# A change to a kernel

A Trainium2 kernel in raw Bass. Each change is traced through the code before it is run; then its result is given, and at the end why.

## The inputs

From the reference program:

~~~python
kernel_name = 'mk_adj_preln_d2_adj_r2_c76716'
_drawn_inputs = setup_inputs
def setup_inputs(seed: int=0):
    np.random.seed(seed)
    _w = jnp.asarray
    def _rec_inputs():
        import jax
        import jax.numpy as jnp
        _gk = jax.random.key(seed)
        x = -0.000929 + 1 * jax.random.normal(jax.random.fold_in(_gk, 1), (4096, 128), jnp.float32)
        _a = jax.random.bernoulli(jax.random.fold_in(_gk, 2), 0.00195312, (4096, 4096))
        _a = jnp.logical_or(_a, jnp.swapaxes(_a, -1, -2))
        _a = jnp.logical_or(_a, jnp.eye(4096, dtype=bool))
        adj = _a.astype(jnp.int32)
        return (x, adj)
    x, adj = _rec_inputs()
    def _L0_gnn_setup():
        import jax, jax.numpy as jnp
        import numpy as np
        from jax import lax
        N = 4096
        D = 128
        CHUNK = 128
        key = jax.random.key(seed)
        k1, k2 = jax.random.split(key)
        x = jax.random.normal(k1, (N, D), dtype=jnp.float32)
        adj = jax.random.randint(k2, (N, N), 0, 2, dtype=jnp.int32)
        return {'x': x, 'adj': adj}
    _L0_gnn_all = _L0_gnn_setup()
    _L0_gnn_in = {k: v for k, v in _L0_gnn_all.items() if k in ()}
    del _L0_gnn_all
    def _L1_gnn_setup():
        import jax, jax.numpy as jnp
        import numpy as np
        N = 4096
        D_IN = 128
        D_OUT = 128
        ALPHA = 0.2
        NEG = -9000000000000000.0
        key = jax.random.key(seed)
        k1, k2, k3, k4 = jax.random.split(key, 4)
        input = jax.random.normal(k1, (N, D_IN), dtype=jnp.float32)
        adj = jax.random.randint(k2, (N, N), 0, 2, dtype=jnp.int32)
        lim_w = 1.414 * np.sqrt(6.0 / (D_IN + D_OUT))
        W = jax.random.uniform(k3, (D_IN, D_OUT), jnp.float32, -lim_w, lim_w)
        lim_a = 1.414 * np.sqrt(6.0 / (2 * D_OUT + 1))
        a = jax.random.uniform(k4, (2 * D_OUT, 1), jnp.float32, -lim_a, lim_a)
        return {'input': input, 'adj': adj, 'W': W, 'a': a}
    _L1_gnn_all = _L1_gnn_setup()
    _L1_gnn_in = {k: v for k, v in _L1_gnn_all.items() if k in ('W', 'a')}
    del _L1_gnn_all
    return {'x': x, 'adj': adj, 'L1_gnn_W': _L1_gnn_in['W'], 'L1_gnn_a': _L1_gnn_in['a']}
def setup_inputs(seed=0):
    import zlib
    import numpy as np
    out = dict(_drawn_inputs(seed))
    spreads = {}
    factors = {}
    for name, (base, spread) in spreads.items():
        noise = np.random.default_rng([zlib.crc32(name.encode()), seed]).standard_normal(out[name].shape)
        drawn = base * np.exp(spread * noise) if base else spread * noise
        out[name] = jnp.asarray(drawn.astype(out[name].dtype))
    for name, factor in factors.items():
        out[name] = (out[name] * factor).astype(out[name].dtype)
    return out
~~~

## The kernel

This version passes the check below. Parts that the changes do not touch are left out, as marked.

~~~python
import math
import concourse.bass as bass
from concourse import mybir
from contextlib import ExitStack
F32, F16, I32, U16 = mybir.dt.float32, mybir.dt.float16, mybir.dt.int32, mybir.dt.uint16
ALU, ACT, AX = mybir.AluOpType, mybir.ActivationFunctionType, mybir.AxisListType
P = 128
N = 4096
D = 128
C = N // P
TI = 512
TILES = N // TI
ROWS = TI // P
PAIR = 2
STEPS = C // PAIR
UNIT = 4
UNITS = STEPS // UNIT
UCOLS = UNIT * PAIR * P
W = PAIR * TI
MARK = 1024.0
HSCALE = 4096.0
QUAD = 4
SUBSETS = 1 << QUAD
GROUPS = C // QUAD
WORDS = GROUPS * P
SLOTS = 8
FETCHES = 6
NG = 4
MID = 64.5
EPS = 1e-5
FAR = 2.0 ** 93
ALPHA = 0.2
TINY = 1e-18
STEEP_LOG = 32.0
STEEP = math.exp(STEEP_LOG)
def gnn_two_layers(nc, x, adj, w, a, out):
    ctx = ExitStack()
    with ctx:
        def sb(name, shape, dt, at=None):
            return (at or ctx).enter_context(nc.sbuf_tensor(name, shape, dt))
# ... lines 41 to 45 left out
        edge_units = nc.dram_tensor("edge_units", (TILES * UNITS * P, UNIT * W), F16).ap()
        subset_max = nc.dram_tensor("subset_max", (SUBSETS * WORDS, D), F32).ap()
        w_in, x1_in = ctx.enter_context(nc.semaphore("w_in")), ctx.enter_context(nc.semaphore("x1_in"))
# ... lines 49 to 51 left out
        with ExitStack() as maxima:
# ... lines 53 to 55 left out
            with ExitStack() as layer0:
# ... lines 57 to 60 left out
                layers(nc, adj, x_rows, w, a, edge_units, subset_max, out_rows, w_sb, a12, w_in, x1, x1_in, h_hi, h_lo, ident_h, ident32, order_w, bit_w, word,
                       best, left, found)
def wait_apart(eng, sem, value, passed):
    eng.wait_ge(sem, value)
    eng.sem_inc(passed, 1)
def layers(nc, adj, x_rows, w, a, edge_units, subset_max, out_rows, w_sb, a12, w_in, hs, x1_in, h_hi, h_lo, ident_h, ident32, order_w, bit_w, word,
           best, left, found):
    ctx = ExitStack()
    with ctx:
        sb = lambda name, shape, dt: ctx.enter_context(nc.sbuf_tensor(name, shape, dt))
        ps = lambda name, shape, dt: ctx.enter_context(nc.psum_tensor(name, shape, dt))
        sem = lambda name: ctx.enter_context(nc.semaphore(name))
        PAIRS = TILES * STEPS
        LAG = 6
        RESTS = 6
        KEEP = 2
        KEPT = 3
        STAGES = 4
        LOADS = PAIRS // KEEP
        AHEAD = 4
        KCOLS = KEEP * PAIR * P
        stage = sb("stage", [P, STAGES, ROWS, KCOLS], I32)
        ones_h = sb("ones_h", [P, P], F16)
        edge_t = sb("edge_t", [P, KEPT * KEEP, W], F16)
        depth = sb("depth", [P, 4, W], F16)
        first = sb("first", [P, 4, W], F16)
        second = sb("second", [P, 4, W], F16)
        rest = sb("rest", [P, RESTS, W], F16)
        acc = sb("acc", [P, 2, W], F32)
        keys = sb("keys", [P, 2, ROWS, WORDS], F32)
        tops = sb("tops", [P, C, SLOTS], I32)
        neg = sb("neg", [P, 1], F32)
        mid = sb("mid", [P, 1], F32)
        ones = sb("ones", [P, P], F32)
        over = sb("over", [P, 2], F32)
        std_eps = sb("std_eps", [P, C + 2], F32)
        curves_sb = sb("curves_sb", [P, 2 * C + 7], F32)
        redo_flag = sb("redo_flag", [1, 1], I32)
        pick_ps = [ps(f"pick_ps{i}", [P, W], F32) for i in range(2)]
        order_ps = ps("order_ps", [P, W], F32)
        late_ps = ps("late_ps", [P, W], F32)
        flip_ps, key_ps = late_ps[:, 0:TI].bitcast(F16), late_ps[:, TI:W]
        HALF = C // 2
        EIGHTH = C // 8
        QUARTER = C // 4
        xs = best.rearrange("p (c d) -> p c d", d=D)
        lent = found.rearrange("p n s d -> p (n s d)")
        word_i = lent[:, 0:WORDS].bitcast(I32).rearrange("p (g w) -> p g w", g=GROUPS)
        diff_i, diff = lent[:, WORDS:WORDS + P].bitcast(I32), lent[:, WORDS + P:WORDS + 2 * P]
        x_stats = lent[:, WORDS + 2 * P:WORDS + 2 * P + 6 * C].rearrange("p (c s) -> p c s", s=6)
        x_mom = lent[:, WORDS + 4 * P:WORDS + 4 * P + 2 * C].rearrange("p (c s) -> p c s", s=2)
        x_std, x_rstd, x_eps = lent[:, WORDS + 5 * P:WORDS + 5 * P + C], lent[:, WORDS + 6 * P:WORDS + 6 * P + C], lent[:, WORDS + 7 * P:WORDS + 7 * P + 1]
        x_in = [sem(f"x_in{i}") for i in range(4)]
        iotas, x_var, x_root, x_step = sem("iotas"), sem("x_var"), sem("x_root"), sem("x_step")
        hs_ready, hi_ready, lo_ready = sem("hs_ready"), sem("hi_ready"), sem("lo_ready")
        lo_first = sem("lo_first")
        landed = [sem(f"landed{i}") for i in range(STAGES)]
        kept = [sem(f"kept{i}") for i in range(KEPT)]
        consts_made = sem("consts_made")
        flipped, edge_ready, ordered = sem("flipped"), sem("edge_ready"), sem("ordered")
        first_ready, depth_ready, second_ready, rest_ready = sem("first_ready"), sem("depth_ready"), sem("second_ready"), sem("rest_ready")
        picked, raised = sem("picked"), sem("raised")
        digested, keyed, folded = sem("digested"), sem("keyed"), sem("folded")
        topped, halved, reduced = sem("topped"), sem("halved"), sem("reduced")
        gathered = [[sem(f"gathered{i}_{k}") for k in range(2)] for i in range(NG)]
        chained, cleared = sem("subset_joined"), sem("subset_cleared")
        saved = [sem(f"saved{i}") for i in range(4)]
        saved_one = sem("saved_one")
        over_ready = sem("over_ready")
        again_go, again_in, again_sel, again_pick, again_max = (sem("again_" + e) for e in ("go", "in", "sel", "pick", "max"))
        apart_pe, apart_dve, apart_sp = (sem("apart_" + e) for e in ("pe", "dve", "sp"))
        anew_x, anew_rows, anew_mom, anew_std, anew_scaled, anew_h, anew_col, anew_moved, anew_step = (
            sem("anew_" + e) for e in ("x", "rows", "mom", "std", "scaled", "h", "col", "moved", "step"))
        CHAINS = ((3, 1, 2), (7, 3, 4), (15, 7, 8), (11, 3, 8), (5, 1, 4), (13, 5, 8), (6, 2, 4), (14, 6, 8), (9, 1, 8), (10, 2, 8), (12, 4, 8))
        SINGLES = {1: 0, 2: 1, 4: 2, 8: 3}
        subset_rows = subset_max.rearrange("(m p g) d -> m p g d", p=P, g=GROUPS)
        one_of = lambda b: hs.rearrange("p (g b) d -> p b g d", b=QUAD)[:, b, :, :]
        spare = lambda i: keys[:, 1, i, :].rearrange("p (g d) -> p g d", d=D)
        slot_of = {m: i % 4 for i, (m, _, _) in enumerate(CHAINS)}
        many_of = lambda m: one_of(SINGLES[m]) if m in SINGLES else spare(slot_of[m])
        GR = C // ROWS
        LAST = GR - 1
        PARTS = ((0, 1), (1, 2), (2, 4), (4, 6), (6, LAST), (LAST, GR))
        TRIO = 3
        ORDER = [(q, c) for lo, hi in ((0, 2),) + PARTS[2:] for q in range(TRIO) for c in range(lo * ROWS, hi * ROWS)]
        ORDER += [(q, c) for q in range(TRIO, TILES) for c in range(C)]
        PLACE = {at: n for n, at in enumerate(ORDER)}
        ENDS = [PLACE[q, C - 1] for q in range(TILES)]
        LOADED = list(dict.fromkeys(q * UNITS + c // (UNIT * PAIR) for q, c in ORDER))
        UNIT_AT = {m: k for k, m in enumerate(LOADED)}
        UNIT_END = [max(n for n, (q, c) in enumerate(ORDER) if q * UNITS + c // (UNIT * PAIR) == m) for m in LOADED]
        HALVED = (PAIRS - 1 - STEPS - 2 - LAG) // QUAD + 1
        EDGES = 4
        WEIGHTS = 6
        ALL = TILES * C
        PER = UNIT * PAIR
# ... lines 157 to 166 left out
        def carve(cols):
            marks[0] += cols
            return room[:, marks[0] - cols:marks[0]]
# ... lines 170 to 178 left out
        APART = TI // 2
        THIRD = 136
# ... lines 181 to 215 left out
        with nc.Block() as block:
            @block.sync
            def _(sp):
                def load(n):
                    q, u = n // (STEPS // KEEP), n % (STEPS // KEEP)
                    sp.dma_start(stage[:, n % STAGES, :, :],
                                 adj[q * TI:(q + 1) * TI, u * KCOLS:(u + 1) * KCOLS].rearrange("(r p) j -> p r j", p=P)).then_inc(landed[n % STAGES], 16)
                def keep(n):
                    at, m = n % KEPT * KEEP, n * KEEP // UNIT
                    to = n * KEEP % UNIT * W
                    sp.wait_ge(edge_ready, (n + 1) * KEEP)
                    sp.dma_start(edge_units[m * P:(m + 1) * P, to:to + KEEP * W],
                                 edge_t[:, at:at + KEEP, :].rearrange("p s n -> p (s n)")).then_inc(kept[n % KEPT], 16)
# ... lines 229 to 246 left out
                for m in range(EDGES):
                    sp.wait_ge(flipped, (LOADS - STAGES + m + 1) * KEEP)
                    at = LOADED[m]
                    sp.dma_start(units[:, m, :], edge_units[at * P:(at + 1) * P, :]).then_inc(edge_in[m], 16)
# ... lines 251 to 262 left out
                with sp.If(redo > 0):
                    sp.dma_start(hs[:, :, :], x_rows).then_inc(anew_x, 16)
                    with sp.Fori(0, TILES) as q:
                        with sp.Fori(0, UNITS) as u:
                            with sp.Fori(0, UNIT * PAIR) as k:
                                wait_apart(sp, again_go, (q * UNITS + u) * (UNIT * PAIR) + k + 1, apart_sp)
                                sp.dma_start(edge_t[:, 0, 0:TI], edge_units[bass.ds((q * UNITS + u) * P, P), bass.ds(k * TI, TI)]).then_inc(again_in, 16)
                    with sp.Fori(0, C) as r:
                        wait_apart(sp, redo_go, r + 1, passed_sp)
# ... lines 272 to 277 left out
            def _(pool):
                pool.iota(diff_i, pattern=[[1, P]], base=0, channel_multiplier=-1).then_inc(iotas, 1)
                pool.iota(word_i, pattern=[[1, GROUPS], [GROUPS, P]], base=0, channel_multiplier=0).then_inc(iotas, 1)
                pool.wait_ge(hs_ready, 4)
                for i in range(2, 8):
                    pool.wait_ge(hi_ready, i // 2 + 1)
                    part = slice(i * EIGHTH, (i + 1) * EIGHTH)
                    nc.gpsimd.tensor_tensor(h_lo[:, part, :], hs[:, part, :], h_hi[:, part, :], ALU.subtract).then_inc(lo_ready, 1)
                pool.wait_ge(hs_ready, 4)
                for m, b in SINGLES.items():
                    nc.gpsimd.dma_start(subset_rows[m], one_of(b)).then_inc(saved_one, 16)
                for i, (m, part, bit) in enumerate(CHAINS):
                    pool.wait_ge(chained, i + 1)
                    nc.gpsimd.dma_start(subset_rows[m], spare(i % 4)).then_inc(saved[i % 4], 16)
                pool.wait_ge(saved[3], 32)
                nc.gpsimd.memset(spare(3), 0.0).then_inc(cleared, 1)
                pool.wait_ge(cleared, 1)
                nc.gpsimd.dma_start(subset_rows[0], spare(3)).then_inc(saved[3], 16)
                pool.wait_ge(saved_one, 64)
                for i in range(4):
                    pool.wait_ge(saved[i], 48)
                for n in range(C):
                    if n == LAST * ROWS - 2:
                        pool.wait_ge(folded, LAST)
                        pool.wait_ge(w_in, 48)
                        nc.gpsimd.tensor_scalar(a_wide[:, D:2 * D], ones[:, :], a12[:, 0:1], None, ALU.mult).then_inc(wide_made, 1)
                        nc.gpsimd.tensor_scalar(a_wide[:, 0:D], ones[:, :], a12[:, 1:2], None, ALU.mult).then_inc(wide_made, 1)
                    pool.wait_ge(topped, n + 1)
                    if n >= NG:
                        pool.wait_ge(reduced, n - NG + 1)
                    for s in range(FETCHES):
                        if n < LAST * ROWS - 1:
                            pool.wait_ge(raised, 2 * (STEPS + 2 + QUAD * n) + 4 + s)
                        else:
                            b, t = (n, s - 2) if s >= 2 else (n - 1, FETCHES + s - 2)
                            pool.wait_ge(gathered[b % NG][t % 2], 16 * (FETCHES // 2 * (b // NG) + t // 2 + 1))
                        nc.gpsimd.indirect_dma_start(found[:, n % NG, s, :], None, subset_max,
                                                     bass.IndirectOffsetOnAxis(tops[:, n, s:s + 1], 0)).then_inc(gathered[n % NG][s % 2], 16)
                def cut(q):
                    if q >= 2:
                        pool.wait_ge(stored[q % 2], 16 * (q // 2))
                    pool.wait_ge(normed, (q + 1) * ROWS)
                    al, ll = att[:, q % 2, :, :], low[:, q % 2, :, :]
                    nc.gpsimd.tensor_scalar(ll, al, 0.0, None, ALU.min).then_inc(low_made, 1)
                    nc.gpsimd.tensor_scalar(al, al, 0.0, -1.0, ALU.max, ALU.add).then_inc(kept_made, 1)
                    pool.wait_ge(kept_made, q + 1)
                    nc.gpsimd.tensor_tensor(al, al, x1[:, q * ROWS:(q + 1) * ROWS, :], ALU.add).then_inc(summed_up, 1)
                    pool.wait_ge(summed_up, q + 1)
                    pool.wait_ge(low_exp, q + 1)
                    nc.gpsimd.tensor_tensor(ll, ll, al, ALU.add).then_inc(finished, 1)
                    pool.wait_ge(finished, q + 1)
                    nc.gpsimd.dma_start(out_rows[:, q * ROWS:(q + 1) * ROWS, :], ll).then_inc(stored[q % 2], 16)
                for q in range(TILES - 1):
                    cut(q)
            @block.scalar
            def _(act):
                def edges(g):
                    act.wait_ge(flipped, g + 1)
                    n = g // KEEP
                    if g % KEEP == 0 and n >= KEPT:
                        act.wait_ge(kept[n % KEPT], 16 * (n // KEPT))
                    nc.scalar.activation(edge_t[:, g % (KEPT * KEEP), :], flip_ps[:, :].bitcast(U16), ACT.Sign).then_inc(edge_ready, 1)
                def select(g):
                    act.wait_ge(ordered, g + 1)
                    if g >= 4:
                        act.wait_ge(picked, 2 * g - 7)
                        act.wait_ge(second_ready, g // 2 - 1)
                        act.wait_ge(rest_ready, g // 2 - 1)
                    nc.scalar.activation(first[:, g % 4, :], order_ps[:, :], ACT.Relu, scale=-1.0, bias=neg[:, :]).then_inc(first_ready, 1)
                    nc.scalar.activation(depth[:, g % 4, :], order_ps[:, :], ACT.Abs, bias=mid[:, :]).then_inc(depth_ready, 1)
                def key(n):
                    q, g = n // GROUPS, n % GROUPS
                    if n == GROUPS:
                        for i in range(4):
                            act.wait_ge(saved[i], 48)
                    if g == 0 and q >= 2:
                        act.wait_ge(topped, ROWS * (q - 1))
                    act.wait_ge(digested, 2 * n + 2)
                    nc.scalar.activation(keys[:, q % 2, :, g * P:(g + 1) * P], key_ps[:, :].rearrange("p (r w) -> p r w", w=P), ACT.Copy).then_inc(keyed, 1)
                def spread(i):
                    half = slice(i * HALF, (i + 1) * HALF)
                    act.wait_ge(x_var, i + 1)
                    nc.scalar.activation(x_std[:, half], x_mom[:, half, 1], ACT.Sqrt, bias=x_eps).then_inc(x_root, 1)
                def high(i):
                    part = slice(i * QUARTER, (i + 1) * QUARTER)
                    act.wait_ge(hs_ready, i + 1)
                    nc.scalar.activation(h_hi[:, part, :], hs[:, part, :], ACT.Copy).then_inc(hi_ready, 1)
                def move(g):
                    act.wait_ge(col_put, g + 1)
                    nc.scalar.activation(group(h_t, g), col_ps(g)[:, :], ACT.Copy).then_inc(col_took, 1)
                def root(i):
                    lo, hi = PARTS[i]
                    act.wait_ge(mom_made, i + 1)
                    nc.scalar.activation(std[:, lo * ROWS:hi * ROWS], mom[:, lo * ROWS:hi * ROWS, 1], ACT.Sqrt, bias=eps[:, :]).then_inc(std_made, 1)
                def normalise(i):
                    lo, hi = PARTS[i]
                    act.wait_ge(scaled, i + 1)
                    for g in range(lo, hi):
                        for c in range(g * ROWS, (g + 1) * ROWS):
                            nc.scalar.activation(h[:, c, :], x1[:, c, :], ACT.Relu, scale=rstd[:, c:c + 1], bias=shift[:, c:c + 1]).then_inc(h_made, 1)
                        if g > lo:
                            move(g - 1)
# ... lines 380 to 385 left out
                select(0)
                high(1)
                edges(2)
                select(1)
                edges(3)
                select(2)
                high(2)
                high(3)
                for g in range(PAIRS):
                    if g % 2 == 0 and g >= 4:
                        key(g // 2 - 2)
                    if g + 3 < PAIRS:
                        select(g + 3)
                    if g + AHEAD < PAIRS:
                        edges(g + AHEAD)
                    if g == PAIRS - 4:
                        act.wait_ge(small_put, 1)
                        nc.scalar.activation(w_t[:, :], wt_ps, ACT.Copy).then_inc(small_took, 1)
                    if g == PAIRS - 3:
                        act.wait_ge(small_put, 2)
                        nc.scalar.activation(w_sb[:, D:D + 1], wa_ps[:, 0:1], ACT.Copy).then_inc(small_took, 1)
                        nc.scalar.activation(wa[:, :], wa_ps, ACT.Copy).then_inc(small_took, 1)
                    if g == PAIRS - 2:
                        root(0)
# ... lines 410 to 414 left out
                def curve(g):
                    act.wait_ge(wh_put, g + 1)
                    nc.scalar.activation(slope[:, g * ROWS:(g + 1) * ROWS], t_of(g), ACT.Exp, scale=1.0 - ALPHA, bias=shifts[:, 0:1])
                    nc.scalar.activation(gain[:, g * ROWS:(g + 1) * ROWS], t_of(g), ACT.Exp, scale=ALPHA, bias=shifts[:, 1:2]).then_inc(curves, 1)
                    nc.scalar.activation(wh[:, g * ROWS:(g + 1) * ROWS, D], t_of(g), ACT.Exp, scale=ALPHA, bias=shifts[:, 1:2]).then_inc(wh_last, 1)
                def bound(q):
                    if q >= 4:
                        act.wait_ge(made, ENDS[q - 4] + 1)
                    act.wait_ge(source_put, q + 1)
                    nc.scalar.activation(limit[:, q % 4, :], source_ps(q)[:, :], ACT.Exp, scale=ALPHA - 1.0, bias=shifts[:, 0:1]).then_inc(limited, 1)
                def gather_wh(g):
                    act.wait_ge(curves, g + 1)
                    for c in range(g * ROWS, (g + 1) * ROWS):
                        nc.scalar.activation(wh[:, c, 0:D], wh_of(g, c % ROWS), ACT.Copy, scale=gain[:, c:c + 1]).then_inc(wh_made, 1)
                def norm(q):
                    act.wait_ge(rden_made, q + 1)
                    if q >= 2:
                        act.wait_ge(finished, q - 1)
                    for b in range(ROWS):
                        r = q * ROWS + b
                        nc.scalar.activation(att[:, q % 2, b, :], out_ps(q, b)[:, 0:D], ACT.Copy, scale=rden[:, r:r + 1]).then_inc(normed, 1)
                    if q == TILES - 1:
                        act.wait_ge(last_low, 1)
                    else:
                        act.wait_ge(low_made, q + 1)
                    nc.scalar.activation(low[:, q % 2, :, :], low[:, q % 2, :, :], ACT.Exp).then_inc(low_exp, 1)
# ... lines 441 to 469 left out
                with act.If(redo > 0):
                    act.wait_ge(anew_mom, 1)
                    nc.scalar.activation(std, mom[:, :, 1], ACT.Sqrt, bias=eps[:, :]).then_inc(anew_std, 1)
                    act.wait_ge(anew_scaled, 1)
                    for c in range(C):
                        nc.scalar.activation(h[:, c, :], x1[:, c, :], ACT.Relu, scale=rstd[:, c:c + 1], bias=shift[:, c:c + 1]).then_inc(anew_h, 1)
                    for g in range(GR):
                        act.wait_ge(anew_col, g + 1)
                        nc.scalar.activation(group(h_t, g), banks[g][:, :], ACT.Copy).then_inc(anew_moved, 1)
                    for g in range(GR):
                        act.wait_ge(redo_put, 10 + g)
                        nc.scalar.activation(wh[:, g * ROWS:(g + 1) * ROWS, 0:D], banks[g][:, :].rearrange("p (c d) -> p c d", d=D), ACT.Copy).then_inc(redo_wh, 1)
                    with act.Fori(0, C) as r:
                        wait_apart(act, redo_shift, r + 1, passed_act)
                        nc.scalar.activation(score, score, ACT.Exp, bias=top[:, 1:2]).then_inc(redo_exp, 1)
                        wait_apart(act, redo_low, r + 1, passed_act)
                        nc.scalar.activation(low[:, 0, 0, :], low[:, 0, 0, :], ACT.Exp).then_inc(redo_lexp, 1)
                act.end_ifs()
            @block.tensor
            def _(pe):
                def flip(g):
# ... lines 491 to 495 left out
                    if g >= 1:
                        pe.wait_ge(edge_ready, g)
                    for c in range(PAIR):
                        for r in range(ROWS):
# ... lines 500 to 503 left out
                def rank(g):
                    pe.wait_ge(edge_ready, g + 1)
                    if g >= 1:
                        pe.wait_ge(depth_ready, g)
                    for c in range(PAIR):
                        last = nc.tensor.matmul(order_ps[:, c * TI:(c + 1) * TI], order_w[:, :], edge_t[:, g % (KEPT * KEEP), c * TI:(c + 1) * TI],
                                                start=True, stop=True)
                    last.then_inc(ordered, 1)
                def pick(g, k):
                    p = g % STEPS
                    if k == 0:
                        pe.wait_ge(first_ready, g + 1)
                        if g < STEPS // 4:
                            pe.wait_ge(lo_first, 1)
                        elif g < STEPS:
                            pe.wait_ge(lo_ready, g * PAIR // EIGHTH - 1)
                    else:
                        pe.wait_ge(second_ready, g // 2 + 1)
                    if g >= 1:
                        pe.wait_ge(raised, 2 * (g - 1) + k + 1)
                    s = first[:, g % 4, :] if k == 0 else second[:, g % 4, :]
                    for c in range(PAIR):
                        for part, half_h in enumerate((h_hi, h_lo)):
                            last = nc.tensor.matmul(pick_ps[k][:, c * TI:(c + 1) * TI], half_h[:, p * PAIR + c, :],
                                                    s[:, c * TI:(c + 1) * TI], start=part == 0, stop=part == 1)
                    last.then_inc(picked, 1)
                def digest(n, half):
                    if half == 0:
                        pe.wait_ge(rest_ready, n + 1)
                        if n >= 1:
                            pe.wait_ge(keyed, n)
                        nc.tensor.matmul(key_ps[:, :], ones_h[0:1, :], word[0:1, n % GROUPS:n % GROUPS + 1, :].broadcast_to((1, ROWS, P)), start=True, stop=False)
                    for r in range(half * ROWS // 2, (half + 1) * ROWS // 2):
                        for b in range(QUAD):
                            g, c = 2 * n + b // PAIR, b % PAIR
                            last = nc.tensor.matmul(key_ps[:, r * P:(r + 1) * P], rest[:, g % RESTS, c * TI + r * P:c * TI + (r + 1) * P],
                                                    bit_w[:, b, :], start=False, stop=r == ROWS - 1 and b == QUAD - 1)
                    last.then_inc(digested, 1)
                def rows(g):
                    if g == 0:
                        pe.wait_ge(depth_ready, PAIRS)
                        pe.wait_ge(folded, 2)
                    elif g == 2:
                        pe.wait_ge(folded, 4)
                        pe.wait_ge(raised, 2 * PAIRS - 1)
                    elif g == 4:
                        pe.wait_ge(col_took, 4)
                    elif g == 5:
                        pe.wait_ge(limited, 3)
                    elif g == 6:
                        pe.wait_ge(col_took, 5)
                    elif g == LAST:
                        pe.wait_ge(folded, TILES)
                        pe.wait_ge(joined, LAST)
                    for c in range(ROWS):
# ... lines 559 to 568 left out
                        pe.wait_ge(joined, 6)
                    else:
                        pe.wait_ge(col_took, g)
                    pe.wait_ge(h_made, (g + 1) * ROWS)
                    for c in range(ROWS):
                        last = nc.tensor.transpose(col_ps(g)[:, c * P:(c + 1) * P], h[:, g * ROWS + c, :], ident32[:, :])
                    last.then_inc(col_put, 1)
                def sources(q):
                    if q == 0:
                        pe.wait_ge(raised, 2 * PAIRS)
                    elif q == 1:
                        pe.wait_ge(limited, 1)
                    elif q == 3:
                        pe.wait_ge(col_took, GR)
                    elif q == 4:
                        pe.wait_ge(joined, GR)
                    elif q > 4:
                        pe.wait_ge(limited, q - 1)
                    if q < TRIO:
                        pe.wait_ge(col_took, q + 1)
                    nc.tensor.matmul(source_ps(q)[:, :], wa[:, D:2 * D], group(h_t, q), start=True, stop=True).then_inc(source_put, 1)
                def project(g):
# ... lines 591 to 594 left out
                    elif g == 1:
                        pe.wait_ge(keyed, PAIRS // 2)
                    else:
                        pe.wait_ge(wh_made, g * ROWS)
# ... lines 599 to 630 left out
                for g in range(PAIRS):
# ... lines 632 to 636 left out
                    if g == PAIRS - 4:
                        pe.wait_ge(edge_ready, PAIRS)
                        pe.wait_ge(w_in, 48)
                        nc.tensor.transpose(wt_ps, w_sb[:, 0:D], ident32[:, :]).then_inc(small_put, 1)
# ... lines 641 to 688 left out
                with pe.If(redo > 0):
# ... lines 690 to 709 left out
                    for g in range(8):
                        nc.tensor.matmul(banks[g][:, :], wa[:, 0:D], h_t[:, g * TI:(g + 1) * TI], start=True, stop=True).then_inc(redo_put, 1)
                    pe.wait_ge(redo_took, 1)
                    for c in range(C):
# ... lines 714 to 735 left out
            def _(dve):
                V = nc.vector
                def chain(i):
                    m, part, bit = CHAINS[i]
                    if i >= 4:
                        dve.wait_ge(saved[i % 4], 16 * (i // 4))
                    if i:
                        dve.wait_ge(chained, i)
                    V.tensor_tensor(spare(i % 4), many_of(part), one_of(SINGLES[bit]), ALU.max).then_inc(chained, 1)
                def seconds(m):
                    at = 2 * m % 4
                    dve.wait_ge(depth_ready, 2 * m + 2)
                    if m >= 2:
                        dve.wait_ge(picked, 4 * (m - 1))
                    V.tensor_scalar(second[:, at:at + 2, :], depth[:, at:at + 2, :], MID - 1, None, ALU.is_equal).then_inc(second_ready, 1)
                def rests(m):
                    at, to = 2 * m % 4, 2 * m % RESTS
                    if 2 * m >= RESTS:
                        dve.wait_ge(digested, 2 * (m - RESTS // 2 + 1))
                    V.tensor_scalar(rest[:, to:to + 2, :], depth[:, at:at + 2, :], MID - 1.5, None, ALU.is_lt).then_inc(rest_ready, 1)
                def take(g, k):
                    q, p = g // STEPS, g % STEPS
                    dve.wait_ge(picked, 2 * g + k + 1)
                    if p == 0 and k == 0:
                        if q >= 2:
                            dve.wait_ge(folded, q - 1)
                        V.tensor_scalar(acc[:, q % 2, :], pick_ps[k][:, :], 0.0, None, ALU.max).then_inc(raised, 1)
                    else:
                        dve.wait_ge(raised, 2 * g + k)
                        V.tensor_tensor(acc[:, q % 2, :], pick_ps[k][:, :], acc[:, q % 2, :], ALU.max).then_inc(raised, 1)
                def fold(q):
                    dve.wait_ge(raised, 2 * (q + 1) * STEPS)
                    V.tensor_tensor(best[:, q * TI:(q + 1) * TI], acc[:, q % 2, 0:TI], acc[:, q % 2, TI:W], ALU.max).then_inc(folded, 1)
                def search(n):
                    dve.wait_ge(keyed, (n // ROWS + 1) * GROUPS)
                    V.max(tops[:, n, :], keys[:, n // ROWS % 2, n % ROWS, :]).then_inc(topped, 1)
                def halve(n, i):
                    low, high = ((0, 3), (3, 6)) if i == 0 else ((0, 1), (1, 2)) if i == 1 else ((0, 1), (2, 3))
                    if i == 0:
                        for k in range(2):
                            dve.wait_ge(gathered[n % NG][k], 16 * FETCHES // 2 * (n // NG + 1))
                    else:
                        dve.wait_ge(halved, 2 * n + i)
                    low, high = found[:, n % NG, low[0]:low[1], :], found[:, n % NG, high[0]:high[1], :]
                    if i < 2:
                        V.tensor_tensor(low, low, high, ALU.max).then_inc(halved, 1)
                    else:
                        V.tensor_tensor(left[:, n:n + 1, :], low, high, ALU.max).then_inc(reduced, 1)
                steps = [0]
                def follow(ins):
                    steps[0] += 1
                    ins.then_inc(x_step, 1)
                    dve.wait_ge(x_step, steps[0])
                def x_stat(i):
                    for k in range(2 * i, 2 * i + 2):
                        dve.wait_ge(x_in[k], 16)
                        for c in range(k * QUARTER, (k + 1) * QUARTER):
                            last = V.bn_stats(x_stats[:, c, :], xs[:, c, :])
                    follow(last)
                def x_moments(i):
                    for c in range(i * HALF, (i + 1) * HALF):
                        last = V.bn_aggr(x_mom[:, c, :], x_stats[:, c, :])
                    last.then_inc(x_var, 1)
# ... lines 799 to 807 left out
                    for k in range(2 * i, 2 * i + 2):
                        if k == 3:
                            dve.wait_ge(hi_ready, 1)
                            V.tensor_tensor(h_lo[:, 0:QUARTER, :], hs[:, 0:QUARTER, :], h_hi[:, 0:QUARTER, :], ALU.subtract).then_inc(lo_first, 1)
                        for c in range(k * QUARTER, (k + 1) * QUARTER):
                            last = V.tensor_scalar(hs[:, c, :], xs[:, c, :], x_mom[:, c, 0:1], x_rstd[:, c:c + 1], ALU.subtract, ALU.mult)
                        last.then_inc(hs_ready, 1)
                V.memset(x_eps, EPS)
                V.memset(eps[:, :], EPS)
                V.memset(neg[:, :], 1.0 - MARK)
                V.memset(mid[:, :], MARK - MID)
                V.memset(ones[:, :], 1.0)
                V.memset(ones_h[:, :], 1.0)
                dve.wait_ge(iotas, 1)
                follow(V.tensor_copy(diff, diff_i))
                V.tensor_scalar(ident_h[:, :], diff, 0.0, None, ALU.is_equal)
                follow(V.tensor_scalar(ident32[:, :], diff, 0.0, -MARK, ALU.is_equal, ALU.mult))
                follow(V.scalar_tensor_tensor(out=order_w[:, :], in0=diff, scalar=0.0, in1=ident32[:, :], op0=ALU.is_gt, op1=ALU.add))
                V.tensor_scalar(ident32[:, :], diff, 0.0, None, ALU.is_equal)
                for b in range(QUAD):
# ... lines 828 to 838 left out
                def link(ins):
                    count[0] += 1
                    ins.then_inc(step, 1)
                    dve.wait_ge(step, count[0])
                def merge(g):
                    dve.wait_ge(rows_put, g + 1)
                    dve.wait_ge(reduced, (g + 1) * ROWS)
                    lg = left[:, g * ROWS:(g + 1) * ROWS, :].rearrange("p c d -> p (c d)")
                    V.tensor_tensor(lg, row_ps(g)[:, :], lg, ALU.max).then_inc(joined, 1)
                def add(g):
                    dve.wait_ge(joined, g + 1)
                    xg = x1[:, g * ROWS:(g + 1) * ROWS, :].rearrange("p c d -> p (c d)")
                    lg = left[:, g * ROWS:(g + 1) * ROWS, :].rearrange("p c d -> p (c d)")
                    V.scalar_tensor_tensor(out=xg, in0=lg, scalar=1.0 / HSCALE, in1=xg, op0=ALU.mult, op1=ALU.add).then_inc(x1_made, 1)
                def stat(g):
                    dve.wait_ge(x1_made, g + 1)
                    for c in range(g * ROWS, (g + 1) * ROWS):
                        last = V.bn_stats(stats[:, c, :], x1[:, c, :])
                    link(last)
                def moments(i):
                    lo, hi = PARTS[i]
                    for c in range(lo * ROWS, hi * ROWS):
                        last = V.bn_aggr(mom[:, c, :], stats[:, c, :])
                    link(last)
                    V.sem_inc(mom_made, 1)
                def scales(i):
                    lo, hi = PARTS[i]
                    cut = lambda t: t[:, lo * ROWS:hi * ROWS]
                    mean, spread = mom[:, lo * ROWS:hi * ROWS, 0], mom[:, lo * ROWS:hi * ROWS, 1]
                    V.tensor_scalar(cut(var), spread, EPS, None, ALU.add)
                    dve.wait_ge(std_made, i + 1)
                    link(V.reciprocal(cut(rstd), cut(std)))
                    link(V.tensor_tensor(cut(square), cut(rstd), cut(rstd), ALU.mult))
                    link(V.tensor_tensor(cut(square), cut(square), cut(var), ALU.mult))
                    link(V.tensor_scalar(cut(square), cut(square), -0.5, 1.5, ALU.mult, ALU.add))
                    link(V.tensor_tensor(cut(rstd), cut(rstd), cut(square), ALU.mult))
                    V.scalar_tensor_tensor(out=cut(shift), in0=mean, scalar=-1.0, in1=cut(rstd), op0=ALU.mult, op1=ALU.mult).then_inc(scaled, 1)
                seconds(0)
                for g in range(PAIRS):
                    q, p = g // STEPS, g % STEPS
                    take(g, 0)
                    if g % 2 == 0:
                        rests(g // 2)
                    elif g + 1 < PAIRS:
                        seconds(g // 2 + 1)
                    if g == PAIRS - 2:
                        scales(0)
                    if g == PAIRS - 1:
                        stat(1)
                        moments(1)
# ... lines 889 to 909 left out
                def cap(q):
                    dve.wait_ge(limited, q + 1)
                    V.tensor_scalar(limit[:, q % 4, :], limit[:, q % 4, :], STEEP, None, ALU.min).then_inc(capped, 1)
                    dve.wait_ge(capped, q + 1)
                def weigh(n):
                    q, c = ORDER[n]
                    m, k = UNIT_AT[q * UNITS + c // PER], c % PER
                    if k == 0:
                        dve.wait_ge(edge_in[m % EDGES], 16 * (m // EDGES + 1))
                    if n >= WEIGHTS:
                        dve.wait_ge(mixed, n - WEIGHTS + 1)
                    V.scalar_tensor_tensor(out=weight[:, n % WEIGHTS, :], in0=limit[:, q % 4, :], scalar=slope[:, c:c + 1],
                                           in1=units[:, m % EDGES, k * TI:(k + 1) * TI], op0=ALU.max, op1=ALU.mult).then_inc(made, 1)
                def sums(q):
                    dve.wait_ge(mixed, ENDS[max(q, TRIO - 1)] + 1)
                    for b in range(ROWS):
                        r = q * ROWS + b
                        V.tensor_copy(den[:, r:r + 1], out_ps(q, b)[:, D:D + 1]).then_inc(den_made, 1)
                def invert(q):
                    dve.wait_ge(den_made, (q + 1) * ROWS)
                    V.reciprocal(rden[:, q * ROWS:(q + 1) * ROWS], den[:, q * ROWS:(q + 1) * ROWS]).then_inc(rden_made, 1)
                dve.wait_ge(wh_put, 1)
                V.tensor_reduce(peaks[:, 0:1], t_of(0), AX.X, ALU.max).then_inc(t_top, 1)
                merge(2)
                dve.wait_ge(t_turned, 1)
                V.tensor_reduce(peaks[0:1, 1:2], turn_ps, AX.X, ALU.max).then_inc(t_all, 1)
                merge(3)
                dve.wait_ge(t_spread, 1)
                V.tensor_scalar(shifts[:, 1:2], spread_ps, -ALPHA, None, ALU.mult).then_inc(shifted, 1)
                V.tensor_scalar(shifts[:, 0:1], spread_ps, ALPHA - 1.0, None, ALU.mult).then_inc(shifted, 1)
                search(C - 4)
                def join(n):
                    for i in range(3):
                        halve(n, i)
# ... lines 944 to 1044 left out
                with dve.If(redo > 0):
# ... lines 1046 to 1096 left out
                    STEPS_R = 8
# ... lines 1098 to 1126 left out
def kernel(x, adj, L1_gnn_W, L1_gnn_a):
# ... lines 1128 to 1132 left out
    for name, arr in (("x", x), ("adj", adj), ("w", L1_gnn_W), ("a", L1_gnn_a)):
        arr = np.ascontiguousarray(arr)
        arrays[name] = arr
        args.append(nc.dram_tensor(name, arr.shape, mybir.dt.from_np(arr.dtype), kind="ExternalInput").ap())
    out = nc.dram_tensor("out", (N, D), F32, kind="ExternalOutput").ap()
# ... lines 1138 to 1141 left out
~~~

## The check

Each version is built for the chip and then run in the instruction-level simulator with its race detector on. The run must end, and the outputs must be finite and agree with the reference within bounds. A version can fail by a data race, a semaphore race, a deadlock, NaN or inf, wrong values, a read of memory that it has not written, or a refusal by the build. The simulator fills memory that was never written with NaN and refuses most reads of bytes that still belong to an earlier tile.

## Change 1, to the kernel above

~~~diff
--- before.py
+++ after.py
@@ -2,7 +2,7 @@
 import concourse.bass as bass
 from concourse import mybir
 from contextlib import ExitStack
-F32, F16, I32, U16 = mybir.dt.float32, mybir.dt.float16, mybir.dt.int32, mybir.dt.uint16
+F32, F16, I32 = mybir.dt.float32, mybir.dt.float16, mybir.dt.int32
 ALU, ACT, AX = mybir.AluOpType, mybir.ActivationFunctionType, mybir.AxisListType
 P = 128
 N = 4096
@@ -19,6 +19,7 @@
 W = PAIR * TI
 MARK = 1024.0
 HSCALE = 4096.0
+ONE_BITS = 15360.0
 QUAD = 4
 SUBSETS = 1 << QUAD
 GROUPS = C // QUAD
@@ -89,8 +90,6 @@
         acc = sb("acc", [P, 2, W], F32)
         keys = sb("keys", [P, 2, ROWS, WORDS], F32)
         tops = sb("tops", [P, C, SLOTS], I32)
-        neg = sb("neg", [P, 1], F32)
-        mid = sb("mid", [P, 1], F32)
         ones = sb("ones", [P, P], F32)
         over = sb("over", [P, 2], F32)
         std_eps = sb("std_eps", [P, C + 2], F32)
@@ -99,7 +98,7 @@
         pick_ps = [ps(f"pick_ps{i}", [P, W], F32) for i in range(2)]
         order_ps = ps("order_ps", [P, W], F32)
         late_ps = ps("late_ps", [P, W], F32)
-        flip_ps, key_ps = late_ps[:, 0:TI].bitcast(F16), late_ps[:, TI:W]
+        flip_ps, flip_i, key_ps = late_ps[:, 0:TI].bitcast(F16), late_ps[:, 0:TI].bitcast(I32), late_ps[:, TI:W]
         HALF = C // 2
         EIGHTH = C // 8
         QUARTER = C // 4
@@ -336,15 +335,20 @@
                     n = g // KEEP
                     if g % KEEP == 0 and n >= KEPT:
                         act.wait_ge(kept[n % KEPT], 16 * (n // KEPT))
-                    nc.scalar.activation(edge_t[:, g % (KEPT * KEEP), :], flip_ps[:, :].bitcast(U16), ACT.Sign).then_inc(edge_ready, 1)
+                    nc.scalar.activation(edge_t[:, g % (KEPT * KEEP), :].bitcast(I32), flip_i[:, :], ACT.Copy, scale=ONE_BITS).then_inc(edge_ready, 1)
                 def select(g):
                     act.wait_ge(ordered, g + 1)
                     if g >= 4:
                         act.wait_ge(picked, 2 * g - 7)
                         act.wait_ge(second_ready, g // 2 - 1)
                         act.wait_ge(rest_ready, g // 2 - 1)
-                    nc.scalar.activation(first[:, g % 4, :], order_ps[:, :], ACT.Relu, scale=-1.0, bias=neg[:, :]).then_inc(first_ready, 1)
-                    nc.scalar.activation(depth[:, g % 4, :], order_ps[:, :], ACT.Abs, bias=mid[:, :]).then_inc(depth_ready, 1)
+                    nc.scalar.activation(first[:, g % 4, :], order_ps[:, :], ACT.Relu, scale=-1.0, bias=1.0 - MARK).then_inc(first_ready, 1)
+                    nc.scalar.activation(depth[:, g % 4, :], order_ps[:, :], ACT.Abs, bias=MARK - MID).then_inc(depth_ready, 1)
+                def begin(q):
+                    act.wait_ge(picked, 2 * q * STEPS + 1)
+                    if q >= 2:
+                        act.wait_ge(folded, q - 1)
+                    nc.scalar.activation(acc[:, q % 2, :], pick_ps[0][:, :], ACT.Relu).then_inc(raised, 1)
                 def key(n):
                     q, g = n // GROUPS, n % GROUPS
                     if n == GROUPS:
@@ -392,6 +396,8 @@
                 high(2)
                 high(3)
                 for g in range(PAIRS):
+                    if g % STEPS == 0:
+                        begin(g // STEPS)
                     if g % 2 == 0 and g >= 4:
                         key(g // 2 - 2)
                     if g + 3 < PAIRS:
@@ -754,15 +760,10 @@
                         dve.wait_ge(digested, 2 * (m - RESTS // 2 + 1))
                     V.tensor_scalar(rest[:, to:to + 2, :], depth[:, at:at + 2, :], MID - 1.5, None, ALU.is_lt).then_inc(rest_ready, 1)
                 def take(g, k):
-                    q, p = g // STEPS, g % STEPS
+                    q = g // STEPS
                     dve.wait_ge(picked, 2 * g + k + 1)
-                    if p == 0 and k == 0:
-                        if q >= 2:
-                            dve.wait_ge(folded, q - 1)
-                        V.tensor_scalar(acc[:, q % 2, :], pick_ps[k][:, :], 0.0, None, ALU.max).then_inc(raised, 1)
-                    else:
-                        dve.wait_ge(raised, 2 * g + k)
-                        V.tensor_tensor(acc[:, q % 2, :], pick_ps[k][:, :], acc[:, q % 2, :], ALU.max).then_inc(raised, 1)
+                    dve.wait_ge(raised, 2 * g + k)
+                    V.tensor_tensor(acc[:, q % 2, :], pick_ps[k][:, :], acc[:, q % 2, :], ALU.max).then_inc(raised, 1)
                 def fold(q):
                     dve.wait_ge(raised, 2 * (q + 1) * STEPS)
                     V.tensor_tensor(best[:, q * TI:(q + 1) * TI], acc[:, q % 2, 0:TI], acc[:, q % 2, TI:W], ALU.max).then_inc(folded, 1)
@@ -814,8 +815,6 @@
                         last.then_inc(hs_ready, 1)
                 V.memset(x_eps, EPS)
                 V.memset(eps[:, :], EPS)
-                V.memset(neg[:, :], 1.0 - MARK)
-                V.memset(mid[:, :], MARK - MID)
                 V.memset(ones[:, :], 1.0)
                 V.memset(ones_h[:, :], 1.0)
                 dve.wait_ge(iotas, 1)
@@ -876,7 +875,8 @@
                 seconds(0)
                 for g in range(PAIRS):
                     q, p = g // STEPS, g % STEPS
-                    take(g, 0)
+                    if p > 0:
+                        take(g, 0)
                     if g % 2 == 0:
                         rests(g // 2)
                     elif g + 1 < PAIRS:
~~~

### Trace

**Step 1. The hunks in order.**
- `U16` leaves the dtype line.
- `ONE_BITS = 15360.0` is new.
- SBUF tensors `neg` and `mid`, 4 bytes per partition each, go.
- `flip_i` is a new I32 view of `late_ps[:, 0:TI]`, the same 2 KiB bank as `flip_ps`.
- `edges` turns from Sign over u16 into Copy with a scale over int32 pairs, into `edge_t` viewed as I32.
- `select` takes float biases in place of `neg` and `mid`.
- `begin(q)` is new on ScalarE: it reads `pick_ps[0]`, writes `acc[:, q % 2, :]`, increments `raised`.
- The ScalarE loop calls `begin(g // STEPS)` when `g % STEPS == 0`.
- `take` loses its first-of-tile branch and its `folded` wait.
- The two memsets go.
- The VectorE loop skips `take(g, 0)` at `p == 0`.

**Step 2. Does the pair copy give the right bits?** `edge_t[:, s, :]` is W = 1024 fp16, so its I32 view is [P, 512], and `flip_i` is [P, 512]. The old line took Sign of u16 words of the transposed adjacency. The transposes sit in omitted lines of `flip`; adjacency entries are 0 or 1, and the words are taken as 0 or 1 likewise. A pair is then a + 65536·b. Times 15360 this is 15360·a + 15360·65536·b, at most 1,006,648,320, below 2^31. The largest is 15·65537·2^10, and 983055 needs 20 bits, so fp32 holds it exactly. The int32 result is 0x3C00 in each half that had a 1, which is fp16 1.0. The passing `gather_wh` already applies a scale with ACT.Copy. The output is SBUF, so the 4-byte PSUM write rule does not enter. Values close.

**Step 3. Does any user lose `neg`, `mid` or `U16`?** The only printed uses were the two activations, the memsets and the Sign line, all replaced. SBUF shrinks. Closed.

**Step 4. Are float biases legal?** The values are -1023.0 and 959.5. The Trainium skill's page on ScalarE: Activation LUTs says scale and bias may be immediates or per-partition pointers. Both are exact in fp32, so `first` and `depth` keep their values. How the builder encodes an arbitrary float bias is not settled by printed lines; a small doubt about the build remains.

**Step 5. Is `begin` the same function, and does it deadlock?** Relu of `pick_ps[0]` equals max with 0.0. VectorE's old first take was of `pick_ps[0]` also. At q = 0: `begin(0)` waits `picked` >= 1, which needs `first_ready` 1 and `lo_first`. `select(0)` and the `high` calls stand before the loop, so ScalarE has issued what these need. `take(0, 1)` then waits `raised` >= 1, met by `begin(0)`. At q = 1, g = 16: `select(16)` was issued at loop trip 13, so `first_ready` reaches 17 without `begin(1)`. At q = 2, g = 32: `folded` >= 1 is `fold(0)`, which the old `take(32, 0)` waited for at the same place. No cycle shows.

**Step 6. Is `acc` ordered?** `begin(q)` writes half q % 2. For q >= 2 the wait on `folded` covers the last reader of that half. `take(g, 1)` waits `raised` >= 2g + 1 before reading. At g = 16 that is 33; VectorE alone supplies 32 increments beforehand (the first tile: one by `begin(0)`, 31 by takes), so 33 needs `begin(1)` too. This wait closes.

**Step 7. With two engines incrementing `raised`, does every value still name one event?** Formerly VectorE made all increments, in order. Now take g = 16.
- `pick(16, 0)` waits `raised` >= 2·15 + 0 + 1 = 31, met by `take(15, 0)`. It does not wait for `take(15, 1)`, whose increment should be the 32nd.
- `begin(1)` waits `picked` >= 33, that is, for `pick(16, 0)`. It has no wait on `raised` and, with q = 1, none on `folded`.
- So after `take(15, 0)`, the increments of `take(15, 1)` on VectorE and of `begin(1)` on ScalarE both start from `raised` = 31. Either may make it 32.

**Step 8. Does some other chain force `take(15, 1)` ahead of `begin(1)`?** ScalarE's preceding work at trip 15 is `select(18)` and `edges(19)`. `select(18)` waits `picked` >= 29, `second_ready` >= 8, `rest_ready` >= 8. Those are `seconds(7)`, issued at trip 13, and `rests(7)`, issued at trip 14 before `take(15, 1)`. `edges(19)` waits `flipped` and perhaps `kept`, which hang on transposes and `edge_ready`. On TensorE the printed waits of `pick`, `rank` and `digest` are on `raised`, `edge_ready`, `depth_ready`, `rest_ready`, `keyed`. The only one that would name `take(15, 1)` is in `pick(16, 1)`, and its natural place is after `pick(16, 0)`. The body of the TensorE loop is partly omitted, so no order is claimed from it; no printed line supplies the edge.

**Step 9. Who waits on the ambiguous value 32?** `pick(16, 1)` waits `raised` >= 2·15 + 1 + 1 = 32, meaning `take(15, 1)` has finished reading `pick_ps[1]`. If `begin(1)` supplies the 32nd, TensorE may write `pick_ps[1]` while VectorE still reads it. `fold(0)` waits `raised` >= 2·16 = 32 as well, to see the last maximum of `acc[:, 0, :]`; the Trainium skill's page on VectorE: DVE Perf Modes warns that same-engine order does not make a read after a write safe, but the wait for 33 in `take(16, 1)`, which VectorE passes before `fold(0)`, already covers it. The same happens at g = 32, 48 and so on, at values 64, 96.

**Step 10. Does likely timing hide it?** `take(15, 1)` probably ends before the longer chain of `pick(16, 0)` and `begin(1)`. The values may then come out right. That does not order the increments: the wait at 32 can still be met by either engine's.

**Step 11. Weighing.** The pair copy, the Relu and the `acc` reuse close. The float bias leaves a small chance of a build refusal, which would come first. The `raised` count holds from the first tile boundary on every schedule as an ambiguous wait, and the overwrite of `pick_ps[1]` is its possible consequence. The forecast is a semaphore race at the first tile boundary, with a data race on `pick_ps[1]` as the alternative report.

Verdict before the run: it fails with a semaphore race (chance of passing: 13 in 100).

### Result

The version failed with a semaphore race.

~~~text
SemaphoreRace: PE (I-3630) waits for semaphore $130 raised >= 32, which can be met by DVE (I-9621) (incremented it to 32) and also by Activation (I-1610) (incremented it to 33): on hardware the wait may pass after either.
~~~

## Trying a fix

Step 7 found it. PE's wait for raised >= 32 is step 9's pick(16, 1); DVE's increment to 32 is take(15, 1), Activation's to 33 is begin(1). begin(q) must wait for 2 * q * STEPS on raised, which orders it at every tile boundary, fold included.

~~~diff
--- before.py
+++ after.py
@@ -347,4 +347,6 @@
                 def begin(q):
                     act.wait_ge(picked, 2 * q * STEPS + 1)
+                    if q >= 1:
+                        act.wait_ge(raised, 2 * q * STEPS)
                     if q >= 2:
                         act.wait_ge(folded, q - 1)
~~~

begin(1) now increments only after take(15, 1) has made 32, and take(16, 1) already waits for 33, so the increments of raised form one chain. No cycle arises: take(15, 1) needs pick(15, 1) and earlier ScalarE work, nothing after begin(1). The message shows Activation reaching 33, so begin(1) did run. Left-out TensorE lines and the untested end values of the pair copy remain the risk. Chance of passing: 88 in 100.

The patched version passed the check.

The run confirms that the added wait removes the message's race and that the version builds, ends and gives values within bounds; it was not run on a chip. The patch cures the fault. It gives up the overlap of `begin(q)` with the preceding tile's last take, and ScalarE work queued behind `begin(q)` is held too. Raising the wait of `pick(q * STEPS, 0)` to `2 * q * STEPS` would be another place.

## Why change 1 failed

An increment that a wait for at least a count did not count, but that could meet the wait in place of one it counted, must be ordered after that wait, or after the increments that the wait counted; this is the check's rule. `begin(1)` was ordered after neither the wait for 32 nor `take(15, 1)`. In the passing kernel VectorE made every increment of `raised` in queue order, and each take but the first of a tile waited for the count before its own.

A chip could be harmed (not run): if `begin(1)` supplied the count early, TensorE could overwrite `pick_ps[1]` during a read of that bank, which the Trainium skill's PSUM page describes as a collision error.

The trace in hindsight. Step 7 decided it, and step 9 named the wait and the possible victim, `pick_ps[1]`. Step 6 is false in one phrase: "VectorE alone supplies 32 increments beforehand". VectorE supplies 31 and `begin(0)` one; its conclusion, that `take(16, 1)` needs `begin(1)` too, stands. Step 8's list of the printed TensorE waits is incomplete: `pick` waits on `first_ready`, `lo_first`, `lo_ready` and `second_ready` too. None of these puts `take(15, 1)` ahead of `pick(16, 0)`, so its conclusion stands.

Step 2 rested partly on the left-out `flip`; the patched version keeps the pair copy and its outputs agree with the reference. The float-bias doubt of steps 4 and 11 is settled: the patched version builds and passes with those biases. The overwrite of `pick_ps[1]` that step 9 named is closed there, since the count of 32 now includes `take(15, 1)`.

To carry over. When one increment of a counting semaphore moves to another engine, look for an order that puts it after the preceding increment by the old engine, or after every wait for that preceding count; with neither, such a wait can be met by either increment.
